# A change to a kernel

A Trainium2 kernel in raw Bass. Each change is traced through the code before it is run; then its result is given, and at the end why.

## The inputs

From the reference program:

~~~python
kernel_name = 'mk_xattn_ffn_d1_seqx_r8_5c5219'
~~~

The reference program's inputs, by name, type and shape:

~~~text
x: float32 [1, 1024, 128]
ctx_1024: float32 [1, 6404, 128]
mask_BxS2_bf1: bool [1, 6404]
L0_xattn_Wq: float32 [128, 1024]
L0_xattn_Wk: float32 [128, 256]
L0_xattn_Wv: float32 [128, 256]
L0_xattn_Wo: float32 [1024, 128]
L0_xattn_rel_pos_bias: float32 [16, 384]
L0_ffn_weight: float32 [128, 128]
L0_ffn_aux_weight1: float32 [128, 128]
L0_ffn_aux_weight2: float32 [128, 128]
L0_ffn_bias: float32 [128]
~~~

## The kernel

This version passes the check below. Parts that the changes do not touch are left out, as marked.

~~~python
from contextlib import ExitStack
import concourse.bass as bass
from concourse import mybir
ALU = mybir.AluOpType
ACT = mybir.ActivationFunctionType
AX = mybir.AxisListType
F32 = mybir.dt.float32
F32R = mybir.dt.float32r
BF16 = mybir.dt.bfloat16
F16 = mybir.dt.float16
I32 = mybir.dt.int32
U8 = mybir.dt.uint8
P = 128
ROWS = 1024
KEYS = 6404
DM = 128
HEADS = 16
GROUPS = 4
REP = HEADS // GROUPS
D = 64
CLIP = 383
ALL_TILES = -(-KEYS // 256) * 2
KEYS_PAD = ALL_TILES * P
PAD_TILES = ALL_TILES - KEYS // P
TILES = -(-KEYS // P)
KEY_ITEMS = ALL_TILES // 2
QUERY_ITEMS = ROWS // P * 2
RING = 4
SPARE_PARTS = 6
assert TILES * P % SPARE_PARTS == 0 and 2 * SPARE_PARTS <= QUERY_ITEMS
ITEM = 2 * P
CTX_PART = 512
CTX_PARTS = KEYS_PAD // CTX_PART
# ... lines 34 to 42 stand in the diff
UNIT = 512
HALVES = ROWS // UNIT
BLOCKS = UNIT // P
VCOLS = 2 * D + 1
ONES = 2 * D
AMP = 2 ** 4
SCALE = float(AMP * AMP)
ROOT_PEN = float(2 ** 15)
PEN = ROOT_PEN * ROOT_PEN
TOP_HI, TOP_LO = float(2 ** 15), float(2 ** 4)
ROW_NEGMAX_HI, ROW_PEN, ROW_NEGMAX_LO = 64, 65, 96
EPS = 1e-5
# ... lines 55 to 58 left out
LOADS = -(-KEYS // LOAD)
LOAD_TILES = LOAD // P
FIRST_PIECE = 3
# ... lines 62 to 67 left out
LEAST = -3.0e38
# ... lines 69 to 82 left out
    far = iter([t for t in [*range(last, TILES), *range(last)] if t not in BAND[u]])
# ... lines 84 to 94 left out
    far = [(r, c) for c in [*range(FIRST_PIECE, PIECES), *range(FIRST_PIECE)] for r in range(BLOCKS)
           if not near_piece(u, r, c)]
    odd = [(r, c) for r, c in far if (r ^ 1, c) not in far]
    far = [piece for piece in far if piece not in odd]
    far = far[:BLOCKS] + odd + far[BLOCKS:]
    near = [(r, c) for c in range(FIRST_PIECE) for r in range(BLOCKS) if near_piece(u, r, c)]
    order, at = [], {}
    for j in range(TILES):
        for _ in range(2 if j == DOUBLE_J else 1):
# ... lines 104 to 114 left out
    far, joins = FAR[u][BLOCKS:], []
# ... lines 116 to 119 left out
        far = far[n:]
# ... lines 121 to 127 left out
TABLE = max([t * P + u * UNIT + UNIT for u in range(HALVES) for t in BAND[u]]
            + [ORDER[u][i][1] * PIECE + ORDER[u][i][0] * P + u * UNIT + PIECE for u in range(HALVES) for i in NEAR[u]])
# ... lines 130 to 152 left out
def attention(nc, ins, out):
    outer = ExitStack()
    with outer:
        scr = {"k": nc.dram_tensor("k_scr", [2, GROUPS * D, KEYS_PAD], F16, kind="Internal").ap(),
               "q": nc.dram_tensor("q_scr", [2, HEADS * D, ROWS], F16, kind="Internal").ap(),
               "bias": nc.dram_tensor("bias_scr", [HEADS, TABLE + P], F32, kind="Internal").ap(),
# ... lines 159 to 168 stand in the diff
        kcols = TILES * P
        self.hilo = ctx.enter_context(nc.sbuf_tensor("k_hilo", [P, kcols], F16))
        self.high = ctx.enter_context(nc.sbuf_tensor("k_high", [P, kcols], F16))
        self.seek = ctx.enter_context(nc.sbuf_tensor("k_seek", [P, kcols], F16))
        self.s_seek = [ctx.enter_context(nc.semaphore(f"a_ks{c}")) for c in range(LOADS)]
        self.s_scores = [ctx.enter_context(nc.semaphore(f"a_k{c}")) for c in range(LOADS)]
    def cols(self, c):
        return slice(c * LOAD, min((c + 1) * LOAD, TILES * P))
    def load_seek(self, sp, scr, g, c):
        sp.dma_start(self.seek[0:D, self.cols(c)], scr["k"][0, bass.ds(g * D, D), self.cols(c)]
                     ).then_inc(self.s_seek[c], 16)
    def load_scores(self, sp, scr, g, c):
        for part, to in enumerate((self.hilo[0:D, self.cols(c)], self.hilo[D:P, self.cols(c)])):
            sp.dma_start(to, scr["k"][part, bass.ds(g * D, D), self.cols(c)]
# ... lines 183 to 188 stand in the diff
    if role == "act":
        act.wait_ge(s_dve, base_dve + 6)
        act.activation(sd, var, ACT.Sqrt).then_inc(s_act, 1)
        return
    dve.tensor_reduce(mean, x, AX.X, ALU.add).then_inc(s_dve, 1)
    dve.wait_ge(s_dve, base_dve + 1)
    dve.tensor_scalar(mean, mean, -1.0 / DM, None, ALU.mult).then_inc(s_dve, 1)
    dve.wait_ge(s_dve, base_dve + 2)
    dve.tensor_tensor(xc, x, mean.unsqueeze(2).to_broadcast(wide), ALU.add).then_inc(s_dve, 1)
    dve.wait_ge(s_dve, base_dve + 3)
    dve.tensor_tensor(sq, xc, xc, ALU.mult).then_inc(s_dve, 1)
    dve.wait_ge(s_dve, base_dve + 4)
    dve.tensor_reduce(var, sq, AX.X, ALU.add).then_inc(s_dve, 1)
    dve.wait_ge(s_dve, base_dve + 5)
    dve.tensor_scalar(var, var, 1.0 / DM, EPS, ALU.mult, ALU.add).then_inc(s_dve, 1)
    dve.wait_ge(s_act, base_act + 1)
    dve.reciprocal(rs, sd).then_inc(s_dve, 1)
    dve.wait_ge(s_dve, base_dve + 7)
# ... lines 207 to 213 stand in the diff
        def sem(name):
            return ctx.enter_context(nc.semaphore(name))
        x = sb("x", [P, ROWS // P, DM], F32)
        xc = sb("xc", [P, ROWS // P, DM], F32)
        sq = sb("sq", [P, ROWS // P, DM], F32)
# ... lines 219 to 233 stand in the diff
        most = sb("most", [DM, 4], F32)
        weighed = sb("weighed", [DM, 3], F32)
        bound = sb("bound", [P, 3], F32)
        power = sb("power", [P, 2], F32)
        ratio = sb("ratio", [P, 4], F32)
# ... lines 239 to 278 stand in the diff
        s_v = sem("p_v")
        s_vh = sem("p_vh")
# ... lines 281 to 291 stand in the diff
            if value > 0:
                eng.wait_ge(sem_, value)
        def fill_of(n):
# ... lines 295 to 317 stand in the diff
                    early(n)
                if late is not None and n - ahead >= KEY_ITEMS:
# ... lines 320 to 335 stand in the diff
                    sp.dma_start(dst(part), src[:, :, 0:width]).then_inc(s_out[f % SLOTS], 16)
            def store_values(i):
                sp.wait_ge(s_vl, 2 * i + 2)
                sp.wait_ge(s_ones, 2 if i == KEY_ITEMS // 2 - 1 else 1)
# ... lines 340 to 422 stand in the diff
                after(pe, s_vl, v - 1)
                for t in range(2):
# ... lines 425 to 494 stand in the diff
                dve.tensor_tensor(weighed[:, 0:1], most[:, 0:1], most[:, 3:4], ALU.mult).then_inc(s_bnd, 1)
                dve.tensor_tensor(weighed[:, 1:2], most[:, 1:2], most[:, 3:4], ALU.mult).then_inc(s_bnd, 1)
                dve.tensor_scalar(weighed[:, 2:3], most[:, 2:3], 1.0, None, ALU.mult).then_inc(s_bnd, 1)
# ... lines 498 to 503 left out
                dve.tensor_tensor(ratio[:, 1:2], ratio[:, 0:1], bound[:, 2:3], ALU.mult).then_inc(s_scale, 1)
                dve.wait_ge(s_scale, 3)
                dve.tensor_scalar(ratio[:, 2:3].bitcast(I32), ratio[:, 1:2].bitcast(I32), 1, 0x7F800000,
                                  ALU.logical_shift_right, ALU.bitwise_and).then_inc(s_scale, 1)
                dve.wait_ge(s_scale, 4)
# ... lines 509 to 555 stand in the diff
                    after(act, s_vout[v // 2 % SLOTS], v // 2 // SLOTS * 16)
                src = v_ps[:, v % 2, :].rearrange("p (t g n) -> p g t n", t=2, n=D)
                to = vst[:, v // 2 % SLOTS, :, v % 2 * 2:v % 2 * 2 + 2, :]
                act.activation(to[:, :, :, D:2 * D], src, ACT.Copy).then_inc(s_vh, 1)
            def spare_rows(n):
                part = n - KEY_ITEMS
                if part < 2 * SPARE_PARTS:
                    to, cols = (keys.seek, keys.high)[part // SPARE_PARTS], TILES * P // SPARE_PARTS
                    cols = slice(part % SPARE_PARTS * cols, (part % SPARE_PARTS + 1) * cols)
                    act.activation(to[D:P, cols], mask_row[D:P, cols], ACT.Identity, scale=row_const[D:P, 0:1],
                                   bias=row_const[D:P, 1:2])
            def relative_bias():
                act.wait_ge(s_bias, 16)
# ... lines 569 to 640 stand in the diff
        s_copy = sem("a_copy")
        s_best = sem("a_best")
# ... lines 643 to 649 left out
        s_lo = sem("a_lo")
# ... lines 651 to 655 left out
        def after(eng, sem_, value):
            if value > 0:
                eng.wait_ge(sem_, value)
# ... lines 659 to 680 left out
        def _(sp):
# ... lines 682 to 686 left out
            def load_keys(g, before):
                for c in KEYS_FIRST.values() if before is None else KEYS_ORDER:
# ... lines 689 to 703 stand in the diff
                sp.dma_start(q_low[0:D, u, :], query(h, 1, u)).then_inc(s_q[u], 16)
            def sliding(src, h):
                row = src[h:h + 1, 0:TABLE]
                return bass.AP(row.tensor, row.offset, [[1, P], [1, TABLE]])
            def load_table(h, b):
# ... lines 709 to 721 stand in the diff
                load_query(h, 0)
                if new_group is not None:
# ... lines 724 to 736 stand in the diff
                load_head(h, h // REP if h % REP == 0 else None)
# ... lines 738 to 754 left out
        def _(pe):
# ... lines 756 to 815 left out
            def slot(h, s, more):
                groups = h // REP + 1
                if s + LAG < STEPS or more:
                    scores(*ahead(h, s), groups if s + LAG < STEPS else (h + 1) // REP + 1)
# ... lines 820 to 826 stand in the diff
            through_heads(slot)
        @block.scalar
        def _(act):
# ... lines 830 to 863 left out
            def slot(h, s, more):
                if s in (TILES - 1, STEPS - 1):
                    take_sums(h, s // TILES)
                if s + LAG < STEPS or more:
# ... lines 868 to 874 stand in the diff
            through_heads(slot)
        @block.vector
        def _(dve):
# ... lines 878 to 964 left out
            def slot(h, s, more):
# ... lines 966 to 975 left out
                elif s + LAG == STEPS:
# ... lines 977 to 994 stand in the diff
                low_parts(0, s)
            through_heads(slot)
        @block.gpsimd
        def _(pool):
# ... lines 999 to 1028 left out
        def sb(name, shape, dt):
            return ctx.enter_context(nc.sbuf_tensor(name, shape, dt))
        def sem(name):
            return ctx.enter_context(nc.semaphore(name))
# ... lines 1033 to 1036 left out
        xc = sb("fxc", [P, NB, DM], F32)
        sq = sb("fsq", [P, NB, DM], F32)
        st = sb("fst", [P, 4, NB], F32)
        res = sb("res", [P, NB, DM], F32)
        ident = sb("fident", [P, P], F32)
        wo = sb("wo", [P, NE, DM], F32)
        w = sb("w", [DM, 3, DM], F32)
        bias = sb("bias", [DM, 1], F32)
# ... lines 1045 to 1059 left out
        s_ln = sem("f_ln")
        s_sqrt = sem("f_sqrt")
        s_x1 = sem("f_x1")
        s_res = sem("f_res")
        s_out = sem("f_out")
# ... lines 1065 to 1067 left out
        def normalise(eng, e, done):
            cols = attn[:, :, e * P:(e + 1) * P].rearrange("p r (h n) -> p r h n", h=2)
            eng.tensor_tensor(cols, cols, den[:, :, 2 * e:2 * e + 2].unsqueeze(3).to_broadcast([P, NB, 2, D]),
                              ALU.mult).then_inc(done, 1)
# ... lines 1072 to 1179 left out
    ins = dict(aps)
    attention(nc, ins, aps["out"])
def kernel(x, ctx_1024, mask_BxS2_bf1, L0_xattn_Wq, L0_xattn_Wk, L0_xattn_Wv, L0_xattn_Wo,
# ... lines 1183 to 1188 left out
    ctxT = np.zeros((DM, KEYS_PAD), f32)
# ... lines 1190 to 1192 left out
    mask_col = mask.reshape(-1, P).T
    expo = (np.arange(0, D, 2, dtype=f32) / f32(D)).astype(np.float64)
    inv = (f32(1) / (10000.0 ** expo).astype(f32)).astype(f32)
    inv = np.repeat(inv, 2)[None, :]
# ... lines 1197 to 1203 stand in the diff
    row_const[ROW_PEN, 0], row_const[ROW_PEN, 1] = ROOT_PEN, -ROOT_PEN
    row_const[[ROW_NEGMAX_HI, ROW_NEGMAX_LO], 1] = TOP_HI, TOP_LO
# ... lines 1206 to 1218 stand in the diff
    arrays = {"in_" + k: np.ascontiguousarray(v) for k, v in arrays.items()}
    nc = bacc.Bacc("TRN2", target_bir_lowering=False, num_devices=1)
    aps = {k[3:]: nc.dram_tensor(k, v.shape, mybir.dt.from_np(v.dtype), kind="ExternalInput").ap()
           for k, v in arrays.items()}
    aps["out"] = nc.dram_tensor("out", (P, ROWS // P, DM), F32, kind="ExternalOutput").ap()
# ... lines 1224 to 1226 left out
~~~

## The check

Each version is built for the chip and then run in the instruction-level simulator with its race detector on. The run must end, and the outputs must be finite and agree with the reference within bounds. A version can fail by a data race, a semaphore race, a deadlock, NaN or inf, wrong values, a read of memory that it has not written, or a refusal by the build. The simulator fills memory that was never written with NaN and refuses most reads of bytes that still belong to an earlier tile.

## Change 1, to the kernel above

~~~diff
--- before.py
+++ after.py
@@ -34,9 +34,10 @@
 FILL = 4
 SLOTS = 3
 KEY_FILLS = -(-KEY_ITEMS // FILL)
-TABLE_STARTS = (0, 12, 26, 40)
-TABLE_TILES = [slice(lo, hi) for lo, hi in zip(TABLE_STARTS, TABLE_STARTS[1:] + (ALL_TILES,))]
-MASK_BEFORE = {0: (0,), 2: (1,), 8: (2,), 15: (3,)}
+TERMS = 3
+TABLES = 4
+DVE_NORMALISES = {2: (0, 1), 11: (4, 5), 15: (6, 7)}
+POOL_NORMALISES = {4: 2, 6: 3, 18: 8}
 VALUES_AT = {}
 for _v in range(KEY_ITEMS):
     VALUES_AT.setdefault(1 + _v * (QUERY_ITEMS - 1) // KEY_ITEMS, []).append(_v)
@@ -159,10 +160,11 @@
                "v": nc.dram_tensor("v_scr", [GROUPS, P, ALL_TILES * VCOLS], F16, kind="Internal").ap()}
         v_scale = outer.enter_context(nc.sbuf_tensor("v_scale", [P, 1], F32))
         keys = Keys(nc, outer)
-        project(nc, ins, scr, v_scale, keys)
+        seeking = Seeking(nc, outer)
+        project(nc, ins, scr, v_scale, keys, seeking)
         attn = outer.enter_context(nc.sbuf_tensor("attn", [P, ROWS // P, HEADS * D], F32))
         den = outer.enter_context(nc.sbuf_tensor("den", [P, ROWS // P, HEADS], F32))
-        attend(nc, ins, scr, v_scale, keys, attn, den)
+        attend(nc, scr, v_scale, keys, seeking, attn, den)
         finish(nc, ins, attn, den, out)
 class Keys:
     def __init__(self, nc, ctx):
@@ -183,6 +185,17 @@
                          ).then_inc(self.s_scores[c], 16)
         sp.dma_start(self.high[0:D, self.cols(c)], scr["k"][0, bass.ds(g * D, D), self.cols(c)]
                      ).then_inc(self.s_scores[c], 16)
+class Seeking:
+    def __init__(self, nc, ctx):
+        self.q_seek = ctx.enter_context(nc.sbuf_tensor("q_seek", [P, HALVES, UNIT], F16))
+        self.negmax = ctx.enter_context(nc.sbuf_tensor("negmax", [P, BLOCKS, P], F16))
+        self.near_top = ctx.enter_context(nc.sbuf_tensor("near_top", [P, HALVES, BLOCKS, FIRST_PIECE + 1], F32))
+        self.ident_h = ctx.enter_context(nc.sbuf_tensor("ident_h", [P, P], F16))
+        self.keep = ctx.enter_context(nc.sbuf_tensor("keep", [P, TILES], F32))
+        self.s_qs = [ctx.enter_context(nc.semaphore(f"a_qs{u}")) for u in range(HALVES)]
+    def load(self, sp, scr, h, u):
+        sp.dma_start(self.q_seek[0:D, u, :], scr["q"][0, bass.ds(h * D, D), u * UNIT:(u + 1) * UNIT]
+                     ).then_inc(self.s_qs[u], 16)
 def layer_norm(dve, act, x, xc, sq, st, s_dve, s_act, base_dve, base_act, factor, role):
     mean, var, sd, rs = (st[:, i, :] for i in range(4))
     wide = x.shape
@@ -207,7 +220,7 @@
     dve.tensor_scalar(rs, rs, factor, None, ALU.mult).then_inc(s_dve, 1)
     dve.wait_ge(s_dve, base_dve + 8)
     dve.tensor_tensor(xc, xc, rs.unsqueeze(2).to_broadcast(wide), ALU.mult).then_inc(s_dve, 1)
-def project(nc, ins, scr, v_scale, keys):
+def project(nc, ins, scr, v_scale, keys, seeking):
     with ExitStack() as ctx:
         def sb(name, shape, dt):
             return ctx.enter_context(nc.sbuf_tensor(name, shape, dt))
@@ -219,15 +232,15 @@
         st = sb("st", [P, 4, ROWS // P], F32)
         xT = sb("xT", [DM, ROWS], F32)
         ident = sb("ident", [P, P], F32)
-        wk = sb("wk", [DM, GROUPS * D], F32)
+        wk = sb("wk", [DM, 2, GROUPS * D], F32)
         wv = sb("wv", [DM, GROUPS * D], F32)
-        wq = sb("wq", [DM, HEADS * D], F32)
-        cos_q = sb("cos_q", [P, ROWS // P, D], F32)
-        sin_q = sb("sin_q", [P, ROWS // P, D], F32)
-        cos_k = sb("cos_k", [P, ALL_TILES, D], F32)
-        sin_k = sb("sin_k", [P, ALL_TILES, D], F32)
-        mask_in = sb("mask_in", [P, ALL_TILES], U8)
-        maskf = sb("maskf", [P, ALL_TILES], F32)
+        wq = sb("wq", [DM, 2, HEADS * D], F32)
+        cos_q = sb("cos_q", [P, ROWS], F32)
+        sin_q = sb("sin_q", [P, ROWS], F32)
+        tab_k = sb("tab_k", [P, TABLES, 2, CTX_PART], F32)
+        mask_row = sb("mask_row", [P, KEYS_PAD], U8)
+        mask_b = sb("mask_b", [P, KEYS_PAD], BF16)
+        mask_col = sb("mask_col", [P, ALL_TILES], U8)
         valid = sb("valid", [P, PAD_TILES], F32)
         ctxT = sb("ctxT", [DM, KEYS_PAD], F32)
         largest = sb("largest", [DM, CTX_PARTS], F32)
@@ -239,40 +252,44 @@
         k_scale = sb("k_scale", [P, 1], F32)
         q_scale = sb("q_scale", [P, 1], F32)
         ones = sb("ones", [P, P], F32)
-        t_cos = sb("t_cos", [P, 2, 512], F32)
-        t_sin = sb("t_sin", [P, 2, 512], F32)
-        rot = sb("rot", [P, 2, 512], F32)
+        t_cos = sb("t_cos", [P, TERMS, 512], F32)
+        t_sin = sb("t_sin", [P, TERMS, 512], F32)
+        rot = sb("rot", [P, TERMS, 512], F32)
         parts = sb("parts", [P, SLOTS, 2, FILL * 512], F16)
         vst = sb("vst", [P, SLOTS, GROUPS, 4, VCOLS], F16)
-        prod = ctx.enter_context(nc.psum_tensor("prod", [P, 2, 512], F32))
-        turned = ctx.enter_context(nc.psum_tensor("turned", [P, 2, 512], F32))
-        mask_row = sb("mask_row", [P, TILES * P], U8)
-        row_const = sb("p_row_const", [P, 3], F32)
+        row_const = sb("row_const", [P, 3], F32)
+        bias = sb("p_bias", [HEADS, TABLE + P], F32)
+        far = sb("p_far", [HEADS, 1], F32)
+        straight = ctx.enter_context(nc.psum_tensor("straight", [P, 2, 512], F32))
+        swapped = ctx.enter_context(nc.psum_tensor("swapped", [P, 2, 512], F32))
         v_ps = ctx.enter_context(nc.psum_tensor("v_ps", [P, 2, 512], F32))
         x_ps = ctx.enter_context(nc.psum_tensor("x_ps", [P, 2, 4, P], F32))
         s_x = sem("p_x")
         s_mask = sem("p_mask")
+        s_maskb = sem("p_maskb")
         s_w = sem("p_w")
+        s_wsw = sem("p_wsw")
         s_spare = sem("p_spare")
-        s_tab = [sem(f"p_tab{i}") for i in range(len(TABLE_TILES))]
+        s_tab = [sem(f"p_tab{i}") for i in range(TABLES)]
         s_late = sem("p_late")
+        s_valid = sem("p_valid")
         s_ctx = [sem(f"p_ctx{i}") for i in range(CTX_PARTS)]
         s_ln = sem("p_ln")
         s_sqrt = sem("p_sqrt")
         s_xT = sem("p_xT")
         s_xTs = sem("p_xTs")
-        s_maskf = sem("p_maskf")
         s_masked = sem("p_masked")
         s_ones_f = sem("p_ones_f")
         s_big = sem("p_big")
         s_bnd = sem("p_bnd")
         s_scale = sem("p_scale")
+        s_wk = sem("p_wk")
+        s_wq = sem("p_wq")
         s_wv = sem("p_wv")
         s_bmm = sem("p_bmm")
         s_proj = sem("p_proj")
         s_terms = sem("p_terms")
         s_rot = sem("p_rot")
-        s_turn = sem("p_turn")
         s_hi = sem("p_hi")
         s_lo = sem("p_lo")
         s_out = [sem(f"p_out{i}") for i in range(SLOTS)]
@@ -281,11 +298,10 @@
         s_vl = sem("p_vl")
         s_ones = sem("p_ones")
         s_vout = [sem(f"p_vout{i}") for i in range(SLOTS)]
-        bias = sb("p_bias", [HEADS, TABLE + P], F32)
-        far = sb("p_far", [HEADS, 1], F32)
         s_bias = sem("p_bias_in")
         s_rel = sem("p_rel")
         s_bout = sem("p_bout")
+        s_set = sem("p_set")
         k_dst = scr["k"].rearrange("part (pair p) k -> part p pair k", p=P)
         q_dst = scr["q"].rearrange("part (pair p) k -> part p pair k", p=P)
         def after(eng, sem_, value):
@@ -295,23 +311,14 @@
             return n // FILL if n < KEY_ITEMS else KEY_FILLS + (n - KEY_ITEMS) // FILL
         def query_of(n):
             i = n - KEY_ITEMS
-            return i // FILL % 2 * FILL + i % FILL, i // (2 * FILL)
+            return i // (2 * FILL) * FILL + i % FILL, i // FILL % 2
         def stored(n):
-            f = fill_of(n)
-            slot = parts[:, f % SLOTS]
+            slot = parts[:, fill_of(n) % SLOTS]
             if n < KEY_ITEMS:
-                return slot.rearrange("p part (pair n) -> p part pair n", pair=2)[
-                    :, :, :, n % FILL * ITEM:(n % FILL + 1) * ITEM]
-            return slot.rearrange("p part (pair n) -> p part pair n", pair=4)[
-                :, :, :, (n - KEY_ITEMS) % FILL * P:((n - KEY_ITEMS) % FILL + 1) * P]
-        def turned_of(n):
-            return turned[:, n % 2, :].rearrange("p (pair n) -> p pair n", pair=2 if n < KEY_ITEMS else 4)
-        def key_items(early, ahead=0, late=None):
-            for n in range(KEY_ITEMS + ahead):
-                if n < KEY_ITEMS:
-                    early(n)
-                if late is not None and n >= ahead:
-                    late(n - ahead)
+                first = n % 2 * 1024 + n // 2 % 2 * CTX_PART
+            else:
+                first = (n - KEY_ITEMS) % FILL * UNIT
+            return slot[:, :, first:first + 512]
         def with_values(early, ahead, late, value):
             for n in range(KEY_ITEMS, KEY_ITEMS + QUERY_ITEMS + ahead):
                 if n < KEY_ITEMS + QUERY_ITEMS:
@@ -320,16 +327,17 @@
                     late(n - ahead)
                 for v in VALUES_AT.get(n - KEY_ITEMS, []):
                     value(v)
+        wide = [P, ROWS // P, DM]
         block = ctx.enter_context(nc.Block())
         @block.sync
         def _(sp):
             def load_context(c):
                 cols = slice(c * CTX_PART, (c + 1) * CTX_PART)
                 sp.dma_start(ctxT[:, cols], ins["ctxT"][:, cols]).then_inc(s_ctx[c], 16)
-            def load_tables(i):
-                tiles = TABLE_TILES[i]
-                sp.dma_start(cos_k[:, tiles, :], ins["cos_k"][:, tiles, :]).then_inc(s_tab[i], 16)
-                sp.dma_start(sin_k[:, tiles, :], ins["sin_k"][:, tiles, :]).then_inc(s_tab[i], 16)
+            def load_tables(c):
+                cols = slice(c * CTX_PART, (c + 1) * CTX_PART)
+                sp.dma_start(tab_k[:, c % TABLES, 0, :], ins["cos_k"][:, cols]).then_inc(s_tab[c % TABLES], 16)
+                sp.dma_start(tab_k[:, c % TABLES, 1, :], ins["sin_k"][:, cols]).then_inc(s_tab[c % TABLES], 16)
             def store(f, dst, width):
                 for part in range(2):
                     src = parts[:, f % SLOTS, part, :].rearrange("p (a n) -> p a n", a=dst(part).shape[1])
@@ -340,83 +348,74 @@
                 cols = slice(i * 4 * VCOLS, (i + 1) * 4 * VCOLS)
                 sp.dma_start(scr["v"].rearrange("g p n -> p g n")[:, :, cols],
                              vst[:, i % SLOTS].rearrange("p g t n -> p g (t n)")).then_inc(s_vout[i % SLOTS], 16)
+            def stored_fill(f):
+                sp.wait_ge(s_out[f % SLOTS], 32 * (f // SLOTS + 1))
             def queries(n):
                 i = n - KEY_ITEMS
                 if i < LOADS:
                     keys.load_seek(sp, scr, 0, LOAD_ORDER[i])
-                elif i < 2 * LOADS:
-                    keys.load_scores(sp, scr, 0, i - LOADS)
                 if i % FILL == FILL - 1:
                     sp.wait_ge(s_lo, n + 1)
-                    r, half = query_of(n)
-                    u = r // FILL
-                    store(fill_of(n), lambda part: q_dst[part, :, half * 4:(half + 1) * 4, u * UNIT:(u + 1) * UNIT], UNIT)
+                    pair, u = query_of(n)
+                    first = pair // FILL * FILL
+                    store(fill_of(n), lambda part: q_dst[part, :, first:first + FILL, u * UNIT:(u + 1) * UNIT], UNIT)
+                if i % FILL == 1 and i // FILL in (1, 2):
+                    u = i // FILL - 1
+                    stored_fill(KEY_FILLS + u)
+                    seeking.load(sp, scr, 0, u)
             def values(v):
                 if v % 2 == 1:
                     store_values(v // 2)
+            sp.dma_start(mask_row[:, :], ins["mask_row"].to_broadcast([P, KEYS_PAD])).then_inc(s_mask, 16)
+            sp.dma_start(wk[:, :, :], ins["wk"]).then_inc(s_w, 16)
+            sp.dma_start(wv[:, :], ins["wv"]).then_inc(s_w, 16)
+            for c in range(CTX_PARTS):
+                load_context(c)
+                if c == 6:
+                    sp.dma_start(wq[:, 0, :], ins["wq"][:, 0, :]).then_inc(s_w, 16)
+            for c in range(TABLES):
+                load_tables(c)
             sp.dma_start(x[:, :, :], ins["x"]).then_inc(s_x, 16)
             sp.dma_start(ident[:, :], ins["ident"]).then_inc(s_x, 16)
-            sp.dma_start(wk[:, :], ins["wk"]).then_inc(s_w, 16)
-            sp.dma_start(wv[:, :], ins["wv"]).then_inc(s_w, 16)
-            sp.dma_start(wq[:, :], ins["wq"]).then_inc(s_w, 16)
-            sp.dma_start(mask_in[:, :], ins["mask_col"]).then_inc(s_mask, 16)
-            for c in range(4):
-                load_context(c)
-            load_tables(0)
-            for c in range(4, CTX_PARTS):
-                load_context(c)
-            for i in range(1, len(TABLE_TILES)):
-                load_tables(i)
+            sp.dma_start(wq[:, 1, :], ins["wq"][:, 1, :]).then_inc(s_wsw, 16)
             sp.dma_start(bias[:, :], ins["bias_ext"]).then_inc(s_bias, 16)
             sp.dma_start(row_const[:, :], ins["row_const"]).then_inc(s_spare, 16)
-            sp.dma_start(mask_row[D:P, :], ins["mask_row"][:, 0:TILES * P].to_broadcast([D, TILES * P])
-                         ).then_inc(s_spare, 16)
-            sp.dma_start(cos_q[:, :, :], ins["cos_q"]).then_inc(s_late, 16)
-            sp.dma_start(sin_q[:, :, :], ins["sin_q"]).then_inc(s_late, 16)
-            sp.dma_start(valid[:, :], ins["valid"]).then_inc(s_late, 16)
+            sp.dma_start(mask_col[:, :], ins["mask_col"]).then_inc(s_spare, 16)
+            sp.dma_start(cos_q[:, :], ins["cos_q"]).then_inc(s_late, 16)
+            sp.dma_start(sin_q[:, :], ins["sin_q"]).then_inc(s_late, 16)
+            sp.dma_start(valid[:, :], ins["valid"]).then_inc(s_valid, 16)
             for f in range(KEY_FILLS):
+                for c in range(2 * f, min(2 * f + 2, CTX_PARTS)):
+                    if c + TABLES < CTX_PARTS:
+                        sp.wait_ge(s_terms, 2 * c + 2)
+                        load_tables(c + TABLES)
                 first, last = f * FILL, min((f + 1) * FILL, KEY_ITEMS)
                 sp.wait_ge(s_lo, last)
                 store(f, lambda part: k_dst[part, :, :, first * ITEM:last * ITEM], (last - first) * ITEM)
-            for slot in range(SLOTS):
-                sp.wait_ge(s_out[slot], 32 * len(range(slot, KEY_FILLS, SLOTS)))
+            for f in range(KEY_FILLS - SLOTS, KEY_FILLS):
+                stored_fill(f)
             sp.wait_ge(s_rel, 2)
             sp.dma_start(scr["bias"], bias[:, :]).then_inc(s_bout, 16)
             with_values(queries, 0, None, values)
             sp.wait_ge(s_bout, 16)
+            for f in range(fill_of(KEY_ITEMS + QUERY_ITEMS - 1) - SLOTS + 1, fill_of(KEY_ITEMS + QUERY_ITEMS - 1) + 1):
+                stored_fill(f)
             for slot in range(SLOTS):
-                sp.wait_ge(s_out[slot], 32 * len(range(slot, fill_of(KEY_ITEMS + QUERY_ITEMS - 1) + 1, SLOTS)))
                 sp.wait_ge(s_vout[slot], 16 * len(range(slot, KEY_ITEMS // 2, SLOTS)))
         @block.tensor
         def _(pe):
+            def both(n, w, cols, moving):
+                after(pe, s_terms, n - 1)
+                pe.matmul(straight[:, n % 2, :], w[:, 0, cols], moving, start=True, stop=True)
+                pe.matmul(swapped[:, n % 2, :], w[:, 1, cols], moving, start=True, stop=True).then_inc(s_proj, 1)
             def project_keys(n):
-                pe.wait_ge(s_ctx[n * ITEM // CTX_PART], 16)
-                after(pe, s_terms, n - 1)
-                for t in range(2):
-                    mm = pe.matmul(prod[:, n % 2, t * 256:(t + 1) * 256], ctxT[:, n * ITEM + t * P:n * ITEM + (t + 1) * P],
-                                   wk[:, :], start=True, stop=True)
-                mm.then_inc(s_proj, 1)
-            def transpose_keys(n):
-                pe.wait_ge(s_rot, n + 1)
-                after(pe, s_lo, n - 1)
-                for pair in range(2):
-                    for t in range(2):
-                        mm = pe.transpose(turned[:, n % 2, (pair * 2 + t) * P:(pair * 2 + t + 1) * P],
-                                          rot[:, n % 2, t * 256 + pair * P:t * 256 + (pair + 1) * P],
-                                          ident[:, :])
-                mm.then_inc(s_turn, 1)
+                c, pair = n // 2, n % 2
+                if pair == 0:
+                    pe.wait_ge(s_masked, c + 1)
+                both(n, wk, slice(pair * P, (pair + 1) * P), ctxT[:, c * CTX_PART:(c + 1) * CTX_PART])
             def project_queries(n):
-                r, half = query_of(n)
-                pe.wait_ge(s_terms, n - 1)
-                pe.matmul(prod[:, n % 2, :], xT[:, r * P:(r + 1) * P], wq[:, half * 512:(half + 1) * 512],
-                          start=True, stop=True).then_inc(s_proj, 1)
-            def transpose_queries(n):
-                pe.wait_ge(s_rot, n + 1)
-                pe.wait_ge(s_lo, n - 1)
-                for pair in range(4):
-                    cols = slice(pair * P, (pair + 1) * P)
-                    mm = pe.transpose(turned[:, n % 2, cols], rot[:, n % 2, cols], ident[:, :])
-                mm.then_inc(s_turn, 1)
+                pair, u = query_of(n)
+                both(n, wq, slice(pair * P, (pair + 1) * P), xT[:, u * UNIT:(u + 1) * UNIT])
             def project_values(v):
                 if v == 0:
                     pe.wait_ge(s_wv, 1)
@@ -425,70 +424,54 @@
                     mm = pe.matmul(v_ps[:, v % 2, t * 256:(t + 1) * 256], ctxT[:, v * ITEM + t * P:v * ITEM + (t + 1) * P],
                                    wv[:, :], start=True, stop=True)
                 mm.then_inc(s_v, 1)
-            pe.wait_ge(s_w, 48)
-            pe.wait_ge(s_x, 32)
-            project_keys(0)
-            project_keys(1)
             pe.wait_ge(s_ones_f, 1)
             pe.wait_ge(s_bnd, 7)
             pe.matmul(x_ps[:, 0, 0, 0:3], ones[:, :], weighed[:, :], start=True, stop=True).then_inc(s_bmm, 1)
-            transpose_keys(0)
-            for n in range(2, KEY_ITEMS + 1):
-                if n < KEY_ITEMS:
-                    project_keys(n)
-                transpose_keys(n - 1)
+            pe.wait_ge(s_wk, 1)
+            for n in range(KEY_ITEMS):
+                project_keys(n)
+            pe.wait_ge(s_x, 32)
             pe.wait_ge(s_ln, 9)
             pe.wait_ge(s_scale, 1)
             for r in range(ROWS // P):
                 pe.transpose(x_ps[:, r // 4, r % 4, :], xc[:, r, :], ident[:, :]).then_inc(s_xT, 1)
+            pe.wait_ge(s_wq, 1)
             pe.wait_ge(s_xTs, 2)
-            with_values(project_queries, 1, transpose_queries, project_values)
+            with_values(project_queries, 0, None, project_values)
         @block.vector
         def _(dve):
-            def terms(n, shape, cos, sin):
+            def terms(n, cos, sin):
                 dve.wait_ge(s_proj, n + 1)
-                after(dve, s_rot, n - 1)
-                def view(t):
-                    if len(shape) == 3:
-                        return t.rearrange("p (h n) -> p h n", n=D)
-                    return t.rearrange("p (t g n) -> p t g n", g=GROUPS, n=D)
-                src, to = view(prod[:, n % 2, :]), view(t_sin[:, n % 2, :])
-                dve.tensor_tensor(view(t_cos[:, n % 2, :]), src, cos.to_broadcast(shape), ALU.mult)
-                half = shape[:-1] + [D // 2]
-                lead = (slice(None),) * (len(shape) - 1)
-                for a, b in ((0, 1), (1, 0)):
-                    at = lead + (slice(a * D // 2, (a + 1) * D // 2),)
-                    other = lead + (slice(b * D // 2, (b + 1) * D // 2),)
-                    mm = dve.tensor_tensor(to[at], src[other], sin[at].to_broadcast(half), ALU.mult)
-                mm.then_inc(s_terms, 1)
+                after(dve, s_rot, n - TERMS + 1)
+                dve.tensor_tensor(t_cos[:, n % TERMS, :], straight[:, n % 2, :], cos, ALU.mult)
+                dve.tensor_tensor(t_sin[:, n % TERMS, :], swapped[:, n % 2, :], sin, ALU.mult).then_inc(s_terms, 1)
             def key_terms(n):
-                if n * 2 in TABLE_STARTS:
-                    dve.wait_ge(s_masked, 2 * TABLE_STARTS.index(n * 2) + 2)
-                tiles = slice(n * 2, n * 2 + 2)
-                terms(n, [P, 2, GROUPS, D], cos_k[:, tiles, :].unsqueeze(2), sin_k[:, tiles, :].unsqueeze(2))
+                c = n // 2
+                if n % 2 == 0:
+                    dve.wait_ge(s_tab[c % TABLES], 32 * (c // TABLES + 1))
+                terms(n, tab_k[:, c % TABLES, 0, :], tab_k[:, c % TABLES, 1, :])
             def query_terms(n):
-                r, half = query_of(n)
-                terms(n, [P, HEADS // 2, D], cos_q[:, r:r + 1, :], sin_q[:, r:r + 1, :])
+                _, u = query_of(n)
+                cols = slice(u * UNIT, (u + 1) * UNIT)
+                terms(n, cos_q[:, cols], sin_q[:, cols])
             def low(n):
                 dve.wait_ge(s_hi, n + 1)
                 to = stored(n)
-                scale = k_scale if n < KEY_ITEMS else q_scale
-                dve.scalar_tensor_tensor(out=to[:, 1], in0=turned_of(n), scalar=scale[:, :], in1=to[:, 0],
-                                         op0=ALU.mult, op1=ALU.subtract).then_inc(s_lo, 1)
+                dve.tensor_tensor(to[:, 1], rot[:, n % TERMS, :], to[:, 0], ALU.subtract).then_inc(s_lo, 1)
             def value_low(v):
                 dve.wait_ge(s_vh, v + 1)
                 src = v_ps[:, v % 2, :].rearrange("p (t g n) -> p g t n", t=2, n=D)
                 to = vst[:, v // 2 % SLOTS, :, v % 2 * 2:v % 2 * 2 + 2, :]
                 dve.tensor_tensor(to[:, :, :, 0:D], src, to[:, :, :, D:2 * D], ALU.subtract).then_inc(s_vl, 1)
             def scales():
+                dve.wait_ge(s_w, 48)
+                for i, w in enumerate((wk[:, 0, :], wv[:, :], wq[:, 0, :])):
+                    dve.tensor_reduce(most[:, i:i + 1], w, AX.X, ALU.max, apply_absolute_value=True
+                                      ).then_inc(s_bnd, 1)
                 for c in range(CTX_PARTS):
-                    dve.wait_ge(s_ctx[c], 16)
+                    dve.wait_ge(s_masked, c + 1)
                     dve.tensor_reduce(largest[:, c:c + 1], ctxT[:, c * CTX_PART:(c + 1) * CTX_PART], AX.X, ALU.max,
                                       apply_absolute_value=True).then_inc(s_big, 1)
-                dve.wait_ge(s_w, 48)
-                for i, w in enumerate((wk, wv, wq)):
-                    dve.tensor_reduce(most[:, i:i + 1], w[:, :], AX.X, ALU.max, apply_absolute_value=True
-                                      ).then_inc(s_bnd, 1)
                 dve.wait_ge(s_big, CTX_PARTS)
                 dve.tensor_reduce(most[:, 3:4], largest[:, :], AX.X, ALU.max).then_inc(s_bnd, 1)
                 dve.wait_ge(s_bnd, 4)
@@ -509,47 +492,62 @@
                 dve.tensor_scalar(k_scale[:, :], ratio[:, 2:3], 2.0 ** 64, float(AMP), ALU.mult, ALU.mult
                                   ).then_inc(s_scale, 1)
                 dve.wait_ge(s_scale, 5)
+                dve.tensor_scalar(wk[:, :, :], wk[:, :, :], k_scale[:, :], None, ALU.mult).then_inc(s_wk, 1)
                 dve.reciprocal(ratio[:, 3:4], k_scale[:, :]).then_inc(s_scale, 1)
                 dve.wait_ge(s_scale, 6)
                 dve.tensor_scalar(q_scale[:, :], ratio[:, 3:4], SCALE, None, ALU.mult).then_inc(s_scale, 1)
                 dve.tensor_scalar(power[:, 0:1].bitcast(I32), bound[:, 1:2].bitcast(I32), 0x7F800000, None,
                                   ALU.bitwise_and).then_inc(s_scale, 1)
+            def normalise(step):
+                mean, var, sd, rs = (st[:, i, :] for i in range(4))
+                dve.wait_ge(*((s_x, 32) if step == 0 else (s_sqrt, 1) if step == 6 else (s_ln, step)))
+                if step == 0:
+                    mm = dve.tensor_reduce(mean, x[:, :, :], AX.X, ALU.add)
+                elif step == 1:
+                    mm = dve.tensor_scalar(mean, mean, -1.0 / DM, None, ALU.mult)
+                elif step == 4:
+                    mm = dve.tensor_reduce(var, sq[:, :, :], AX.X, ALU.add)
+                elif step == 5:
+                    mm = dve.tensor_scalar(var, var, 1.0 / DM, EPS, ALU.mult, ALU.add)
+                elif step == 6:
+                    mm = dve.reciprocal(rs, sd)
+                else:
+                    mm = dve.tensor_scalar(rs, rs, float(D) ** -0.5, None, ALU.mult)
+                mm.then_inc(s_ln, 1)
+            def late_scales():
                 dve.wait_ge(s_scale, 8)
                 dve.tensor_scalar(power[:, 1:2], power[:, 0:1], 2.0 ** -14, None, ALU.mult).then_inc(s_scale, 1)
                 dve.wait_ge(s_scale, 9)
                 dve.reciprocal(v_scale[:, :], power[:, 1:2]).then_inc(s_scale, 1)
                 dve.wait_ge(s_scale, 10)
                 dve.tensor_scalar(wv[:, :], wv[:, :], v_scale[:, :], None, ALU.mult).then_inc(s_wv, 1)
+                dve.wait_ge(s_wsw, 16)
+                dve.tensor_scalar(wq[:, :, :], wq[:, :, :], q_scale[:, :], None, ALU.mult).then_inc(s_wq, 1)
             dve.memset(ones[:, :], 1.0).then_inc(s_ones_f, 1)
-            dve.wait_ge(s_mask, 16)
-            dve.tensor_copy(maskf[:, :], mask_in[:, :]).then_inc(s_maskf, 1)
-            dve.wait_ge(s_x, 32)
-            layer_norm(dve, None, x[:, :, :], xc[:, :, :], sq[:, :, :], st, s_ln, s_sqrt, 0, 0,
-                       float(D) ** -0.5, "dve")
-            key_terms(0)
-            key_terms(1)
             scales()
-            for n in range(2, KEY_ITEMS + 2):
+            for n in range(KEY_ITEMS + 2):
                 if n < KEY_ITEMS:
                     key_terms(n)
-                low(n - 2)
+                if n >= 2:
+                    low(n - 2)
+                if n == 4:
+                    late_scales()
+                for step in DVE_NORMALISES.get(n, ()):
+                    normalise(step)
             for half in range(2):
                 dve.wait_ge(s_xT, 4 * (half + 1))
                 dve.tensor_copy(xT[:, half * 512:(half + 1) * 512].rearrange("p (r n) -> p r n", r=4),
                                 x_ps[:, half]).then_inc(s_xTs, 1)
-            dve.wait_ge(s_late, 48)
+            dve.wait_ge(s_late, 32)
             with_values(query_terms, 2, low, value_low)
         @block.scalar
         def _(act):
             def high(n):
-                act.wait_ge(s_turn, n + 1)
-                if n == 0:
-                    act.wait_ge(s_scale, 7)
+                act.wait_ge(s_rot, n + 1)
                 f = fill_of(n)
                 if n % FILL == 0 or n >= KEY_ITEMS and (n - KEY_ITEMS) % FILL == 0:
                     after(act, s_out[f % SLOTS], f // SLOTS * 32)
-                scale = k_scale if n < KEY_ITEMS else q_scale
-                act.activation(stored(n)[:, 0], turned_of(n), ACT.Copy, scale=scale[:, :]).then_inc(s_hi, 1)
+                act.activation(stored(n)[:, 0], rot[:, n % TERMS, :], ACT.Copy).then_inc(s_hi, 1)
             def value_high(v):
                 act.wait_ge(s_v, v + 1)
                 if v % 2 == 0:
@@ -569,72 +567,88 @@
                 act.activation(far[:, :], bias[:, 0:1], ACT.Copy, scale=-SCALE).then_inc(s_rel, 1)
                 act.wait_ge(s_rel, 1)
                 act.activation(bias[:, :], bias[:, :], ACT.Identity, scale=SCALE, bias=far[:, :]).then_inc(s_rel, 1)
-            layer_norm(None, act, x[:, :, :], xc[:, :, :], sq[:, :, :], st, s_ln, s_sqrt, 0, 0, 1.0, "act")
+            def seeking_constants():
+                act.wait_ge(s_spare, 32)
+                act.activation(seeking.q_seek[D:P, :, :], mask_row[D:P, 0:ROWS].rearrange("p (u n) -> p u n", u=HALVES),
+                               ACT.Identity, scale=0.0, bias=row_const[D:P, 2:3])
+                act.activation(seeking.keep[:, :], mask_col[:, 0:TILES], ACT.Copy)
+                act.wait_ge(s_x, 32)
+                act.activation(seeking.ident_h[:, :], ident[:, :], ACT.Copy)
+            act.wait_ge(s_mask, 16)
+            for c in range(CTX_PARTS):
+                cols = slice(c * CTX_PART, (c + 1) * CTX_PART)
+                act.activation(mask_b[:, cols], mask_row[:, cols], ACT.Copy).then_inc(s_maskb, 1)
             for n in range(KEY_ITEMS):
+                if n == 2:
+                    seeking_constants()
+                if n == KEY_ITEMS // 2:
+                    layer_norm(None, act, x[:, :, :], xc[:, :, :], sq[:, :, :], st, s_ln, s_sqrt, 0, 0, 1.0, "act")
                 if n == KEY_ITEMS - 3:
                     relative_bias()
                 high(n)
-            act.wait_ge(s_spare, 32)
             with_values(spare_rows, 2, high, value_high)
         @block.gpsimd
         def _(pool):
-            def mask_tables(i):
-                tiles = TABLE_TILES[i]
-                pool.wait_ge(s_tab[i], 32)
-                for tab in (cos_k, sin_k):
-                    pool.tensor_tensor(tab[:, tiles, :], tab[:, tiles, :], maskf[:, tiles].unsqueeze(2).to_broadcast(
-                        [P, tiles.stop - tiles.start, D]), ALU.mult).then_inc(s_masked, 1)
+            mean, rs = st[:, 0, :], st[:, 3, :]
+            def normalise(step):
+                pool.wait_ge(s_ln, step)
+                if step == 2:
+                    mm = pool.tensor_tensor(xc[:, :, :], x[:, :, :], mean.unsqueeze(2).to_broadcast(wide), ALU.add)
+                elif step == 3:
+                    mm = pool.tensor_tensor(sq[:, :, :], xc[:, :, :], xc[:, :, :], ALU.mult)
+                else:
+                    mm = pool.tensor_tensor(xc[:, :, :], xc[:, :, :], rs.unsqueeze(2).to_broadcast(wide), ALU.mult)
+                mm.then_inc(s_ln, 1)
             def rotate(n):
                 pool.wait_ge(s_terms, n + 1)
-                after(pool, s_turn, n - 1)
-                pool.tensor_tensor(rot[:, n % 2, :], t_cos[:, n % 2, :], t_sin[:, n % 2, :], ALU.add
+                after(pool, s_lo, n - TERMS + 1)
+                pool.tensor_tensor(rot[:, n % TERMS, :], t_cos[:, n % TERMS, :], t_sin[:, n % TERMS, :], ALU.add
                                    ).then_inc(s_rot, 1)
             pool.memset(vst[:, :, :, :, ONES], 1.0).then_inc(s_ones, 1)
-            pool.wait_ge(s_maskf, 1)
+            pool.memset(seeking.negmax[:, :, :], 0.0).then_inc(s_set, 1)
+            pool.memset(seeking.near_top[:, :, :, :], LEAST).then_inc(s_set, 1)
+            pool.wait_ge(s_set, 2)
+            pool.memset(seeking.negmax[:, :, ROW_PEN], ROOT_PEN).then_inc(s_set, 1)
+            for c in range(CTX_PARTS):
+                pool.wait_ge(s_ctx[c], 16)
+                pool.wait_ge(s_maskb, c + 1)
+                cols = slice(c * CTX_PART, (c + 1) * CTX_PART)
+                pool.tensor_tensor(ctxT[:, cols], ctxT[:, cols], mask_b[:, cols], ALU.mult).then_inc(s_masked, 1)
             for n in range(KEY_ITEMS + QUERY_ITEMS):
-                for i in MASK_BEFORE.get(n, ()):
-                    mask_tables(i)
                 rotate(n)
-            pool.wait_ge(s_late, 48)
+                if n in POOL_NORMALISES:
+                    normalise(POOL_NORMALISES[n])
+            pool.wait_ge(s_valid, 16)
             last = KEY_ITEMS // 2 - 1
             pool.wait_ge(s_vout[last % SLOTS], 16 * (last // SLOTS))
             for g in range(GROUPS):
                 mm = pool.tensor_copy(vst[:, last % SLOTS, g, 4 - PAD_TILES:4, ONES], valid[:, :])
             mm.then_inc(s_ones, 1)
-def attend(nc, ins, scr, v_scale, keys, attn, den):
+def attend(nc, scr, v_scale, keys, seeking, attn, den):
     with ExitStack() as ctx:
         def sb(name, shape, dt):
             return ctx.enter_context(nc.sbuf_tensor(name, shape, dt))
         def sem(name):
             return ctx.enter_context(nc.semaphore(name))
         k_hilo, k_high, k_seek = keys.hilo, keys.high, keys.seek
+        q_seek, negmax, near_top = seeking.q_seek, seeking.negmax, seeking.near_top
+        ident_h, keep, s_qs = seeking.ident_h, seeking.keep, seeking.s_qs
         s_ks, s_k = keys.s_seek, keys.s_scores
         values = sb("values", [P, TILES, VCOLS], F16)
         table = sb("table", [P, 2, TABLE], F32)
         q_hihi = sb("q_hihi", [P, HALVES, UNIT], F16)
         q_low = sb("q_low", [P, HALVES, UNIT], F16)
-        q_seek = sb("q_seek", [P, HALVES, UNIT], F16)
         prob = sb("prob", [P, P_BUFS, UNIT], F32)
         prob_lo = sb("prob_lo", [P, P_BUFS, UNIT], BF16)
         seen = sb("seen", [P, SEEN_BUFS, 2, PIECE], BF16)
         near_sum = sb("near_sum", [P, 2, PIECE], BF16)
-        near_top = sb("near_top", [P, HALVES, BLOCKS, FIRST_PIECE + 1], F32)
         best = sb("best", [P, HALVES, BLOCKS, PIECE], BF16)
         top = sb("top", [P, 2, BLOCKS], F32)
-        negmax = sb("negmax", [P, BLOCKS, P], F16)
-        ident = sb("aident", [P, P], F32)
-        ident_h = sb("ident_h", [P, P], F16)
-        row_const = sb("row_const", [P, 3], F32)
-        mask_col = sb("mask_col", [P, ALL_TILES], U8)
-        keep = sb("keep", [P, TILES], F32)
         o_sb = sb("o_sb", [P, HALVES, BLOCKS, VCOLS], F32)
         s_ps = ctx.enter_context(nc.psum_tensor("s_ps", [P, S_BUFS, 512], F32))
         a_ps = ctx.enter_context(nc.psum_tensor("a_ps", [P, A_BUFS, 512], F32))
         o_ps = ctx.enter_context(nc.psum_tensor("o_ps", [P, 2, 512], F32))
-        s_c = sem("a_c")
-        s_set = sem("a_set")
         s_val = [sem(f"a_val{c}") for c in range(LOADS)]
-        s_qs = [sem("a_qs0"), sem("a_qs1")]
         s_q = [sem("a_q0"), sem("a_q1")]
         s_tab = sem("a_tab")
         s_seek = sem("a_seek")
@@ -689,15 +703,14 @@
                     lo, hi = c * LOAD_TILES, min((c + 1) * LOAD_TILES, TILES)
                     if before is not None:
                         sp.wait_ge(s_sc, before + KEYS_USED[c])
-                        keys.load_scores(sp, scr, g, c)
+                    keys.load_scores(sp, scr, g, c)
+                    if before is not None:
                         sp.wait_ge(s_pv, before + KEYS_USED[c])
                     sp.dma_start(values[:, lo:hi, :],
                                  scr["v"][g, :, lo * VCOLS:hi * VCOLS].rearrange("p (t n) -> p t n", n=VCOLS)
                                  ).then_inc(s_val[c], 16)
             def query(h, part, u):
                 return scr["q"][part, bass.ds(h * D, D), u * UNIT:(u + 1) * UNIT]
-            def load_seek(h, u):
-                sp.dma_start(q_seek[0:D, u, :], query(h, 0, u)).then_inc(s_qs[u], 16)
             def load_query(h, u):
                 sp.dma_start(q_hihi[0:D, u, :], query(h, 0, u)).then_inc(s_q[u], 16)
                 sp.dma_start(q_hihi[D:P, u, :], query(h, 0, u)).then_inc(s_q[u], 16)
@@ -709,13 +722,13 @@
                 sp.dma_start(table[:, b, :], sliding(scr["bias"], h)).then_inc(s_tab, 16)
             def load_head(h, new_group):
                 sp.wait_ge(s_seek, (h * 2 - 1) * SEEKS)
-                load_seek(h, 0)
+                seeking.load(sp, scr, h, 0)
                 sp.wait_ge(s_pv, (h - 1) * STEPS + 1)
                 load_table(h, h % 2)
                 if new_group is not None:
                     load_seek_keys(new_group, RELOAD_ORDER[:-1], (h * 2 - 1) * SEEKS)
                 sp.wait_ge(s_seek, h * 2 * SEEKS)
-                load_seek(h, 1)
+                seeking.load(sp, scr, h, 1)
                 if new_group is not None:
                     load_seek_keys(new_group, RELOAD_ORDER[-1:])
                 sp.wait_ge(s_sc, h * STEPS - TILES)
@@ -724,13 +737,8 @@
                     load_keys(new_group, h * STEPS - TILES)
                 sp.wait_ge(s_sc, h * STEPS)
                 load_query(h, 1)
-            sp.dma_start(row_const[:, :], ins["row_const"]).then_inc(s_c, 16)
-            load_seek(0, 0)
-            sp.dma_start(ident[:, :], ins["ident"]).then_inc(s_c, 16)
-            sp.dma_start(mask_col[:, :], ins["mask_col"]).then_inc(s_c, 16)
             load_table(0, 0)
             load_query(0, 0)
-            load_seek(0, 1)
             load_keys(0, None)
             load_query(0, 1)
             for h in range(1, HEADS):
@@ -820,7 +828,6 @@
                 for h2, u, j in searched(h, s, more):
                     seek(h2, u, j, h2 // REP + 1, more or j < ROW_STEP)
                 products(h, s, groups)
-            pe.wait_ge(s_set, 7)
             first_search(lambda h, u, j: seek(h, u, j, 1))
             for s in range(LAG):
                 scores(0, s, 1)
@@ -868,7 +875,6 @@
                     exponentials(*ahead(h, s))
                 for search in searched(h, s, more):
                     seek(*search)
-            act.wait_ge(s_set, 7)
             first_search(seek)
             for s in range(LAG):
                 exponentials(0, s)
@@ -977,18 +983,6 @@
                     low_parts(h, STEPS)
                 for search in searched(h, s, more):
                     seek_far(*search)
-            dve.memset(prob[:, 0:HALVES, :], 0.0).then_inc(s_set, 1)
-            dve.memset(near_top[:, :, :, :], LEAST).then_inc(s_set, 1)
-            dve.wait_ge(s_c, 16 * 3)
-            dve.tensor_copy(ident_h[:, :], ident[:, :]).then_inc(s_set, 1)
-            dve.tensor_copy(keep[:, :], mask_col[:, 0:TILES]).then_inc(s_set, 1)
-            dve.wait_ge(s_set, 4)
-            dve.tensor_scalar(q_seek[D:P, :, :], prob[D:P, 0:HALVES, :], row_const[D:P, 2:3], None, ALU.add
-                              ).then_inc(s_set, 1)
-            dve.tensor_copy(negmax[:, :, :], prob[:, 0, :].rearrange("p (r n) -> p r n", n=P)).then_inc(s_set, 1)
-            dve.wait_ge(s_set, 6)
-            dve.tensor_scalar(negmax[:, :, ROW_PEN], prob[:, 0, 0:BLOCKS], ROOT_PEN, None, ALU.add).then_inc(s_set, 1)
-            dve.wait_ge(s_set, 7)
             first_search(seek)
             for s in range(LAG):
                 near_bias(0, s)
@@ -1197,7 +1191,12 @@
     sign = np.where(np.arange(D) < D // 2, -1.0, 1.0).astype(f32)
     def rotary(fn, positions):
         angle = (inv * positions.astype(f32)[:, None]).astype(np.float64)
-        return fn(angle).astype(f32).reshape(-1, P, D).transpose(1, 0, 2)
+        return fn(angle).astype(f32)
+    def two_heads(table):
+        return np.concatenate([table, table], axis=1).T
+    def and_swapped(weight):
+        w = np.asarray(weight)
+        return np.stack([w, np.roll(w.reshape(DM, -1, 2, D // 2), 1, axis=2).reshape(w.shape)], axis=1)
     ext = np.abs(np.arange(TABLE + P) - (ROWS - 1)).clip(0, CLIP)
     bias_ext = np.asarray(L0_xattn_rel_pos_bias)[:, ext]
     row_const = np.zeros((P, 3), f32)
@@ -1206,13 +1205,15 @@
     row_const[ROW_PEN, 2] = ROOT_PEN
     arrays = {
         "x": xr, "ctxT": ctxT, "mask_row": mask[None, :], "mask_col": mask_col,
-        "wq": np.asarray(L0_xattn_Wq), "wk": np.asarray(L0_xattn_Wk), "wv": np.asarray(L0_xattn_Wv),
+        "wq": and_swapped(L0_xattn_Wq), "wk": and_swapped(L0_xattn_Wk), "wv": np.asarray(L0_xattn_Wv),
         "wo": np.asarray(L0_xattn_Wo).reshape(-1, P, DM).transpose(1, 0, 2),
         "w": np.stack([np.asarray(a) for a in (L0_ffn_weight, L0_ffn_aux_weight1, L0_ffn_aux_weight2)], axis=1),
         "bias": np.asarray(L0_ffn_bias)[:, None],
         "bias_ext": bias_ext,
-        "cos_k": rotary(np.cos, np.arange(KEYS_PAD)), "sin_k": sign * rotary(np.sin, np.arange(KEYS_PAD)),
-        "cos_q": rotary(np.cos, np.arange(ROWS)[::-1]), "sin_q": sign * rotary(np.sin, np.arange(ROWS)[::-1]),
+        "cos_k": two_heads(rotary(np.cos, np.arange(KEYS_PAD))),
+        "sin_k": two_heads(sign * rotary(np.sin, np.arange(KEYS_PAD))),
+        "cos_q": two_heads(rotary(np.cos, np.arange(ROWS)[::-1])),
+        "sin_q": two_heads(sign * rotary(np.sin, np.arange(ROWS)[::-1])),
         "valid": (np.arange(KEYS_PAD).reshape(-1, P).T[:, -PAD_TILES:] < KEYS).astype(f32),
         "ident": np.eye(P, dtype=f32), "row_const": row_const,
     }
~~~

### Trace

1. The hunks in order. Constants: `TERMS`, `TABLES` and the normalise schedules replace `TABLE_STARTS` and `MASK_BEFORE`. `Seeking` moves q_seek, negmax, near_top, ident_h, keep and s_qs to the outer stack. `project` buffers: wk and wq gain a swapped copy, tab_k is a ring of four, mask_b is new, t_cos, t_sin and rot get three slots, and PSUM becomes straight, swapped, v_ps, x_ps. `query_of` and `stored` are re-indexed. SP reorders loads, adds table refills, `stored_fill` and q_seek loads. PE drops its key and query transposes. DVE gets `normalise`, `late_scales` and weight scaling. ACT converts the mask and writes the Seeking constants. Pool masks ctxT and takes layer-norm steps 2, 3, 8. `attend` loses its setup and the s_set and s_c waits, and loads the scores itself. The host lays tables out transposed.

2. Sizes. KEYS=6404 gives ALL_TILES=52, KEYS_PAD=6656, KEY_ITEMS=26, TILES=51, CTX_PARTS=13, KEY_FILLS=7, QUERY_ITEMS=16. PSUM: four tensors of two 2 KiB banks make exactly 8.

3. Does SBUF still hold `project`? Outer: keys 39168, v_scale 4, Seeking 2048+1024+128+256+204=3660; 42832. Project: x, xc, sq 12288, st 128, xT 4096, ident 512, weights 2048+1024+8192, q tables 8192, tab_k 16384, mask_row 6656, mask_b 13312, ctxT 26624, ones 512, terms 18432, parts 24576, vst 12384, small tiles about 200. That is about 155560. p_bias is (TABLE+128)*4; BAND's definition is left out, but with CLIP 383 the last band start would be 1280, so TABLE about 1792 and 7680 bytes. The total is near 206 KB against about 208 KiB usable. It fits, by nearly 7 KB.

4. Is the key arithmetic the same? Item n is context part n//2 and pair n%2. `both` yields [128 dims, 512 keys]. `and_swapped` rolls the halves, so the swapped product times signed sin gives the other half, as the old `src[other]` did. `two_heads` gives [128, KEYS_PAD]. k_scale comes from a masked exponent times 2^64 and 16, a power of two, so scaling wk first is exact. Masking ctxT also zeroes masked values; keys become zero as before, and the penalty rows `row_const[ROW_PEN, 0]` still suppress those keys.

5. Does `stored` match the store? Items 4..7 land at 0, 1024, 512, 1536; `store` splits 2048 into two pairs of 1024 and writes keys from 1024. Last fill: items 24, 25 at 0 and 1024, width 512, keys 6144..6655. Queries: i=3 closes pairs 0-3 with u=0, i=7 the same pairs with u=1, i=11 pairs 4-7 with u=0, i=15 u=1; `first` is 0, 0, 4, 4. The layouts agree.

6. Rings. terms(n) waits `s_rot` n-2, so rotate(n-3) has left slot n%3. rotate(n) waits `s_lo` n-2, so low(n-3), itself after high(n-3), has read rot. `both(n)` waits `s_terms` n-1, so item n-2 has left that bank. At n=3: waits 1, 1, 2. The increment sits on the last of each pair on one engine; the PSUM page gives program-order completion for matmuls and strict FIFO for VectorE.

7. Table ring. `load_tables(c + TABLES)` waits `s_terms` 2c+2, the last reader of part c; DVE waits `32 * (c // TABLES + 1)`. Can SP's `s_lo` wait starve it? At f=1 the store needs low(7), done in DVE trip 9, which reads part 4; that was loaded at f=0 on s_terms 2. At f=3 low(15) needs trip 17, part 8, loaded at f=2 on s_terms 10. At f=4 part 12 is loaded on 18. Nothing starves.

8. Startup cycle? ACT waits only `s_mask` and raises s_maskb 13 times; Pool masks each part on `s_ctx` and `s_maskb`; DVE reduces on `s_masked`; PE waits s_bnd 7 (3 + 1 + 3), multiplies, then waits `s_wk`. DVE reaches k_scale at s_scale 5 and then scales wk. All DMAs involved are issued by SP before its first wait. The s_scale numbering stays 6, 7, 8, 9, 10, and wq is scaled after 10, past q_scale's 7, and after `s_wsw`. No cycle forms.

9. Split layer norm: does any s_ln value have rival sources? Steps 0, 1 in DVE trip 2; Pool step 2 after rotate(4) on 2, step 3 after rotate(6) on 3; DVE 4, 5 in trip 11 on 4 and 5; ACT's sqrt before high(13) on 6; DVE 6, 7 in trip 15 on s_sqrt and 7; Pool 8 after rotate(18). Each increment follows the one before, so values are unique. ACT in front of high(13) needs trip 11, whose low(9) needs only high(9). DVE trip 15 needs high(13), which follows the sqrt. PE waits 9 before reading xc.

10. Query phase. PE now has no lagging item; DVE at trip n does terms(n), low(n-2), and ACT high(n-2), so the dependencies run backwards only. `stored_fill(7)` waits s_out[1] ≥ 96, fills 1, 4, 7; `stored_fill(8)` waits s_out[2] ≥ 96, fills 2, 5, 8. Both stores are issued before, at i=3 and i=7, and hold head 0's halves. The next store on slot 1 is fill 10, issued at i=15, so the 96 is unmixed. The closing waits for 8, 9, 10 are 96, 128, 128, all that those slots receive.

11. Who writes the moved tiles? q_seek[D:P] is Identity of mask_row times 0.0 plus `row_const[D:P, 2:3]`, after `s_spare` 32 and the earlier `s_mask`; u8 is finite. ident_h waits `s_x` 32, keep copies mask_col after the same s_spare. negmax is zeroed, then its ROW_PEN column is set after `s_set` 2. near_top gets LEAST. These precede the end of project's block, the same boundary that orders the unsemaphored spare rows and v_scale for attend. q_seek[0:D] carries persistent s_qs, 16 per half for head 0, then `load_head` continues the count.

12. Are removed waits still owed? s_set 7 guarded only the deleted prob zeroing and the moved tiles. Score keys: `load_scores` is now unconditional in `load_keys`, so group 0 still gets 48 per chunk, for every chunk whose values are loaded there. The deciding KEYS_FIRST line is left out, as are attend's unseen uses of `ins`; the printed uses are all gone.

13. Operands. Pool's mask multiply takes fp32 and bf16 in SBUF with fp32 out; the Trainium skill gives no ban on that mix and keeps GpSimd away from PSUM only, which Pool never touches here. DVE terms take one PSUM input each, as the PSUM page requires. x_ps bank 0 is read after four transposes while PE writes bank 1, and the bound read is covered by `s_scale` 1.

14. Weighing: no step ended in a fault. The riskiest new access is q_seek loaded inside project from q_scr while later fills are still being stored; `stored_fill(KEY_FILLS + u)` closes it. Remaining doubt is the SBUF margin and the unseen lines. The forecast is that the version will pass.

Verdict before the run: it passes the check (chance of passing: 86 in 100).

### Result

The version passed the check.

## Why change 1 passed

A near version deadlocked:

~~~text
DeadlockException: Deadlock detected!
simulate(): machine quiescent with 23 timeline(s) still parked — deadlock:
  Core 0: DVE waits for ACT, ACT waits for PL, PL waits for DVE.
  Core 0: DVE is stuck at I-610 (Reciprocal, kernel.py:513): p_sqrt (Sem142) is 0 and must be >= 1. ACT I-893 (Activation, kernel.py:204) would add 1, but comes 3 instructions after I-890, where ACT is stuck.
  Core 0: ACT is stuck at I-890 (EventSemaphore, just before kernel.py:550): p_rot (Sem156) is 16 and must be >= 17. PL I-1129 (TensorTensor, kernel.py:605) would add 1, but comes 1 instruction after I-1128, where PL is stuck; 25 more instructions would add to it.
[cut]
~~~

From that version to this one:

~~~diff
--- before.py
+++ after.py
@@ -582,5 +582,5 @@
                 if n == 2:
                     seeking_constants()
-                if n == KEY_ITEMS // 2 + 4:
+                if n == KEY_ITEMS // 2:
                     layer_norm(None, act, x[:, :, :], xc[:, :, :], sq[:, :, :], st, s_ln, s_sqrt, 0, 0, 1.0, "act")
                 if n == KEY_ITEMS - 3:
~~~

The spot that the near version breaks is the layer norm, now threaded through three engines. On DVE, `DVE_NORMALISES` puts steps 6 and 7 in trip 15, and step 6 waits `s_sqrt` 1. ACT issues the Sqrt at `if n == KEY_ITEMS // 2:`, which is n=13, before high(13). The last item in front of it is high(12), which needs rotate(12). That needs key_terms(12) in DVE trip 12 and `s_lo` 10 from low(9) in trip 11, both before trip 15. The Sqrt's own wait, `s_ln` 6, is met in trip 11. So no cycle forms.

The near version uses `KEY_ITEMS // 2 + 4`, which is 17, so high(16) comes first. That waits `s_rot` 17, from rotate(16), which waits `s_terms` 17, from key_terms(16) in trip 16, behind the stuck trip 15. The message shows this: DVE at I-610 with p_sqrt at 0, ACT at I-890 with p_rot 16 of 17, and PL waiting for DVE. The semaphore PL waits on is not printed; likely it is p_terms.

By the code, 16 would be the latest safe value of `n` there, since high(15) needs nothing from DVE past key_terms(15), issued earlier in trip 15 (not run). The deciding rule, from code and message: each engine takes its stream in order, so a blocked wait holds everything behind it.

On a chip. No chip run of this version is shown, and a pass in the simulator leaves that open.

The trace in hindsight. The forecast was right. Step 9 decided it: it placed the Sqrt between trip 11, which feeds it, and trip 15, which waits on it, and checked high(9) against the first and high(13) against the second. It left out high(12), in front of the Sqrt, which needs key_terms(12) in trip 12; that is still before trip 15. Step 3's table size, about 1792, is a guess, since the lines that define `BAND` are left out; the build's acceptance settles the space doubt. Step 11 leans on the end of project's block as an ordering point, and step 12 on the unseen `KEYS_FIRST`; the pass settles both for the simulator only. Step 14 named the q_seek load as riskiest, a different place from the one the near version broke.

To carry over. When a serial chain is spread over several engines' software-pipelined loops, find for each step the last loop item its engine must finish first, and check that item does not need a trip behind the wait that the step releases.
